# A change to a kernel

A Trainium2 kernel in raw Bass. Each change is traced through the code before it is run; then its result is given, and at the end why.

## The inputs

From the reference program:

~~~python
kernel_name = 'mk_adaln_attn_ffn_d1_seqx_r8_0cfcb1'
~~~

The reference program's inputs, by name, type and shape:

~~~text
x: float32 [8, 128, 128]
cond_1024: float32 [8, 128]
L0_cond_Wx: float32 [128, 128]
L0_cond_Wh: float32 [128, 128]
L0_cond_b: float32 [128]
L0_attn_latent_w: float32 [128, 36]
L0_attn_latent_b: float32 [36]
L0_attn_Wd_w: float32 [16, 128, 36]
L0_attn_Wd_b: float32 [16, 36]
L0_attn_out_w: float32 [576, 128]
L0_attn_out_b: float32 [128]
L0_cond2_conv_b: float32 [128]
L0_cond2_Wp: float32 [128, 128]
L0_cond2_bp: float32 [128]
L0_cond2_Ws: float32 [128, 64]
L0_cond2_bs: float32 [64]
L0_cond2_A_log: float32 [64]
L0_cond2_dt_log: float32 [64]
L0_cond2_Wo: float32 [64, 128]
L0_cond2_bo: float32 [128]
L0_ffn_Wqkv: float32 [6, 128, 3072]
L0_ffn_q_scale: float32 [6, 64]
L0_ffn_k_scale: float32 [6, 64]
L0_ffn_Wo: float32 [6, 1024, 128]
L0_ffn_ln_g: float32 [6, 128]
L0_ffn_ln_b: float32 [6, 128]
L0_ffn_W1: float32 [6, 128, 682]
L0_ffn_b1: float32 [6, 682]
L0_ffn_W2: float32 [6, 341, 128]
L0_ffn_b2: float32 [6, 128]
~~~

## The kernel

This version passes the check below. Parts that the changes do not touch are left out, as marked.

~~~python
from contextlib import ExitStack
import concourse.bass as bass
import numpy as np
from concourse import mybir
ALU = mybir.AluOpType
ACT = mybir.ActivationFunctionType
AX_X = mybir.AxisListType.X
F32 = mybir.dt.float32
BF16 = mybir.dt.bfloat16
F32R = mybir.dt.float32r
I32 = mybir.dt.int32
P = 128
NB = 8
T = 128
D = 128
MASKED = -1e30
AH, AL = 16, 36
ODD = 64
SN = 64
DEPTH, FH, FD, WIN = 6, 16, 64, 32
INNER = FH * FD
FI = 341
FI_CUTS = [(0, 128), (128, 256), (256, FI)]
HALF = FD // 2
UNITS = DEPTH * NB
PV_CUTS = [(0, 6), (6, 11), (11, 16)]
BANK = 512
TANH_CLAMP = 7.99881172180175781
TANH_SMALL = 0.0004
TANH_N = (-2.76076847742355e-16, 2.00018790482477e-13, -8.60467152213735e-11, 5.12229709037114e-08,
          1.48572235717979e-05, 6.37261928875436e-04, 4.89352455891786e-03)
TANH_Q = (1.19825839466702e-06, 1.18534705686654e-04, 2.26843463243900e-03, 4.89352518554385e-03)
# ... lines 33 to 39 stand in the diff
    inv_freq = (1.0 / 10000.0 ** (half / FD)).astype(np.float32)
    t = np.arange(T, dtype=np.float32)
    freqs = t[:, None] * inv_freq[None, :]
    base = ((half + 0.4 * FD) / (1.4 * FD)).astype(np.float32)
    power = (t - T // 2) / np.float32(WIN // 2)
    scale = (base[None, :] ** power[:, None]).astype(np.float32)
    cos, sin = np.cos(freqs), np.sin(freqs)
    rot = [np.concatenate(a, 1) for a in (
        (cos * scale, cos * scale), (sin * scale, -sin * scale),
        (cos / scale, cos / scale), (sin / scale, -sin / scale))]
    i, j = np.arange(T)[:, None], np.arange(T)[None, :]
    causal = np.where(i >= j, 0.0, MASKED)
    window = np.where((i < j) | (i > j + WIN), MASKED, 0.0)
    shift = (j == i + 1).astype(np.float32)
# ... lines 54 to 59 stand in the diff
def heads_of(tile, n, d=FD):
    return tile.rearrange("p (h d) -> p h d", d=d)
def program(nc, A, out):
    ctx = ExitStack()
    with ctx:
        def sb(name, shape, dt=F32):
            return ctx.enter_context(nc.sbuf_tensor(name, shape, dt))
        def sem(name):
# ... lines 68 to 73 stand in the diff
        masks = sb("masks", [P, 2, BANK], BF16)
        rope = sb("rope", [P, 4, FD])
        x_tok = sb("x_tok", [P, NB, D])
        wx = sb("wx", [D, D])
        wh = sb("wh", [D, D])
        rnn_b = sb("rnn_b", [D, 1])
        ones_row = sb("ones_row", [P, D])
# ... lines 81 to 97 left out
        o_w = sb("o_w", [P, 2, INNER // P, D])
# ... lines 99 to 106 left out
        hT = sb("hT", [D, T + 1, NB])
        xT = sb("xT", [D, T + 1, NB])
        X1 = sb("X1", [P, NB, D])
        X = sb("X", [P, NB, D])
# ... lines 111 to 117 left out
        qT = sb("qT", [P, 8, T])
        kT = sb("kT", [P, 8, T])
# ... lines 120 to 156 left out
        hgT = sb("hgT", [P, 3, T])
        o_fin = sb("o_fin", [P, NB, D])
        w_part = sb("w_part", [P, 2, 2, D], F32R)
        h_now = sb("h_now", [P, NB])
# ... lines 161 to 166 stand in the diff
        f_now = sb("f_now", [P, 2 * NB])
        f_part = sb("f_part", [P, 2 * NB, 2])
        z_sq = sb("z_sq", [P, 2 * NB])
        z_neg = sb("z_neg", [P, 2 * NB])
        z_part = sb("z_part", [P, 2 * NB, 2])
        f_term = sb("f_term", [P, 2 * NB, 5])
        f_tmp = sb("f_tmp", [P, 8, 2 * NB])
        q_term = sb("q_term", [P, NB, 5])
# ... lines 175 to 180 stand in the diff
        adds = [[qkv_w[:, n, 1536 * m:1536 * m + 1536].rearrange("p (n i c) -> p n i c", n=NB, c=3)
                 for m in range(2)] for n in range(2)]
        trace = o_w[:].rearrange("p a k c -> p (a k c)")[:, 0:1536].rearrange("p (n i) -> p n i", n=NB)
        in_x = sem("in_x")
# ... lines 185 to 188 left out
        in_w = sem("in_w")
        stored = sem("stored")
        pool_up = sem("pool_up")
        ones_ready = sem("ones_ready")
        xT_pe = sem("xT_pe")
        xT_sb = sem("xT_sb")
# ... lines 195 to 198 left out
        rnn_const = sem("rnn_const")
        w_split = sem("w_split")
        rnn_op = sem("rnn_op")
        h_ready = sem("h_ready")
        split_done = [sem("split_h"), sem("split_x")]
# ... lines 204 to 210 stand in the diff
        rest_placed = [sem("rest_placed_h"), sem("rest_placed_x")]
        sum_placed = [sem("sum_placed_h"), sem("sum_placed_x")]
        a_q = sem("a_q")
        a_qT = sem("a_qT")
# ... lines 215 to 298 left out
        def value(eng, x):
            return x if isinstance(x, int) else eng.snap(x)
        def place(eng, unit):
            return value(eng, unit % NB), value(eng, unit // NB), value(eng, (unit // NB) % 2)
        def one(tile, n):
            return tile[:, n] if isinstance(n, int) else tile[:, bass.ds(n, 1)].rearrange(
                "p a n -> p (a n)")
        def column(name):
            return A[name].rearrange("(p a) -> p a", a=1)
        def over_rows(ap, n):
            return ap.rearrange("(a n) -> a n", a=1).to_broadcast([P, n])
        @block.sync
        def _(sp):
# ... lines 312 to 317 stand in the diff
            sp.dma_start(masks32[:], A["masks"]).then_inc(in_const, 16)
            sp.dma_start(shift[:], A["shift"]).then_inc(in_const, 16)
            sp.dma_start(rope[:], A["rope"]).then_inc(in_const, 16)
            for n, name in enumerate(("L0_ffn_q_scale", "L0_ffn_k_scale")):
                sp.dma_start(qk_scale[:, n].rearrange("p l d -> p (l d)"),
                             over_rows(A[name].rearrange("l d -> (l d)"), DEPTH * FD)).then_inc(in_const, 16)
            sp.dma_start(wp[:], A["L0_cond2_Wp"]).then_inc(in_const, 16)
            sp.dma_start(conv_b[:], column("L0_cond2_conv_b")).then_inc(in_const, 16)
            sp.dma_start(bp[:], column("L0_cond2_bp")).then_inc(in_const, 16)
            sp.wait_ge(pool_up, 1)
            for at in (0, ODD):
                sp.dma_start(latw[:, at:at + AL], A["L0_attn_latent_w"]).then_inc(in_att, 16)
                sp.dma_start(latb[at:at + AL, :], column("L0_attn_latent_b")).then_inc(in_att, 16)
                sp.dma_start(wd[:, :, at:at + AL],
                             A["L0_attn_Wd_w"].rearrange("(j o) c l -> o c j l", o=2)[at // ODD]).then_inc(in_att, 16)
                sp.dma_start(wdb[at:at + AL, :], A["L0_attn_Wd_b"].rearrange("(j o) l -> o l j", o=2)[at // ODD],
                             allow_slow_non_contiguous=True).then_inc(in_att, 16)
            sp.dma_start(outw[:, 0:4, :], A["L0_attn_out_w"][0:512, :].rearrange("(k p) c -> p k c", p=P)).then_inc(
                in_att, 16)
            sp.dma_start(outw[0:64, 4, :], A["L0_attn_out_w"][512:576, :]).then_inc(in_att, 16)
            sp.dma_start(outb[:], over_rows(A["L0_attn_out_b"], D)).then_inc(in_att, 16)
            sp.dma_start(ws[:], A["L0_cond2_Ws"]).then_inc(in_gate, 16)
            sp.dma_start(bs[:], column("L0_cond2_bs")).then_inc(in_gate, 16)
            sp.dma_start(wo2[:], A["L0_cond2_Wo"]).then_inc(in_gate, 16)
            sp.dma_start(bo2[:], over_rows(A["L0_cond2_bo"], D)).then_inc(in_gate, 16)
            sp.dma_start(gate_z[:, NB * T:NB * T + 1], column("L0_cond2_A_log")).then_inc(in_gate, 16)
            sp.dma_start(gate_z[:, NB * T + 1:NB * T + 2], column("L0_cond2_dt_log")).then_inc(in_gate, 16)
            for src, dst in (("L0_ffn_ln_g", ln_g), ("L0_ffn_ln_b", ln_b)):
                sp.dma_start(dst[:], A[src].rearrange("l c -> c l"), allow_slow_non_contiguous=True).then_inc(in_gate, 16)
            def load_layer(layer, half):
                def row(name):
                    return A[name][bass.ds(layer, 1)]
                for dst, src in (
# ... lines 351 to 353 left out
                    (b1[:, half], row("L0_ffn_b1").to_broadcast([P, 2 * FI])),
                    (w2[:, half, 0:2], row("L0_ffn_W2")[:, 0:256].rearrange("a (k p) c -> p (a k) c", p=P)),
                    (w2[0:FI - 256, half, 2], row("L0_ffn_W2")[:, 256:FI].rearrange("a p c -> p (a c)")),
                    (b2[:, half], row("L0_ffn_b2").to_broadcast([P, D])),
                ):
# ... lines 359 to 365 stand in the diff
            for layer in range(2, DEPTH):
                sp.wait_ge(in_w, LAYER_LOADS * layer)
                sp.wait_ge(x_ready, NB * layer)
                load_layer(layer, layer % 2)
            sp.wait_ge(fin_ready, 1)
            sp.dma_start(out.rearrange("b t c -> t b c"), o_fin[:]).then_inc(stored, 16)
            sp.wait_ge(stored, 16)
        @block.gpsimd
        def _(pool):
# ... lines 375 to 377 left out
            pool.memset(offset[:, 1:2], OFFSET).then_inc(rnn_const, 1)
            pool.wait_ge(rnn_const, 1)
            for r, c in enumerate(TANH_N):
                pool.memset(coef[:, r, 0:NB], c)
            for r, c in enumerate(TANH_Q):
                pool.memset(coef[:, r + len(TANH_N) - len(TANH_Q), NB:2 * NB], c)
            for n in range(2):
                pool.memset(guess[n][:, :, 0:1], OFFSET)
            pool.memset(f_tmp[:], 0.0).then_inc(rnn_const, 1)
            pool.memset(wd[:], 0.0)
            pool.memset(latw[:], 0.0)
            pool.memset(wdb[:], 0.0)
            pool.memset(latb[:], 0.0)
# ... lines 391 to 397 stand in the diff
            pool.memset(eps[:], 1e-5)
            pool.memset(x1T[:], 0.0)
            pool.memset(xsT[:], 0.0)
            pool.memset(decay[:], 1.0).then_inc(pool_up, 1)
            pool.wait_ge(pool_up, 2)
            pool.memset(decay[:, :, 0:1], 0.0)
            for layer in range(DEPTH):
                for n in range(2):
                    pool.tensor_tensor(rope_l[:, layer, 2 * n:2 * n + 2, :], rope[:, 2 * n:2 * n + 2, :],
                                       qk_scale[:, n, layer, :].unsqueeze(1).to_broadcast([P, 2, FD]), ALU.mult)
# ... lines 408 to 442 stand in the diff
                               ALU.add).then_inc(pool_up, 1)
            def keep(i, par, new, mid, old, ahead):
                if mid:
# ... lines 446 to 448 left out
            def slot(i, par, new, score, mid, old, ahead):
                def link(ins, semaphore, count):
                    ins.then_inc(semaphore, 1)
                    pool.wait_ge(semaphore, count)
                i = value(pool, i)
                def chunk(c):
# ... lines 455 to 457 left out
                    o, c_, s_ = (r.rearrange("p (h s d) -> p h s d", s=2, d=HALF)
                                 for r in (qk[:, c, :], rot_c[:, c % 2, :], rot_s[:, c % 2, :]))
                    pool.tensor_tensor(o, c_, s_[:, :, ::-1, :], ALU.add).then_inc(rot_sum, 1)
                    heads_summed = value(pool, four + (c + 1))
                    pool.wait_ge(pool_up, 1)
# ... lines 463 to 467 left out
                    pool.tensor_tensor(heads_of(qk[:, c, :], 8), heads_of(qk[:, c, :], 8),
                                       rs[:, c, :].unsqueeze(2).to_broadcast([P, 8, FD]),
                                       ALU.mult).then_inc(qk_ready, 1)
                def norm():
# ... lines 472 to 475 left out
                    pool.tensor_tensor(xmb[:, par, :], xm[:, par, :], one(b2, half), ALU.add).then_inc(xmb_ready, 1)
# ... lines 477 to 484 left out
        @block.scalar
        def _(act):
            act.wait_ge(xT_pe, 2)
# ... lines 488 to 510 stand in the diff
                two = value(act, 2 * i)
                def exp(n, sub):
                    act.wait_ge(a_sub, sub)
                    act.activation(prob[:, 1024 * n:1024 * n + 1024], prob[:, 1024 * n:1024 * n + 1024], ACT.Exp,
                                   scale=float(D // AH) ** -0.5).then_inc(a_exp, 1)
# ... lines 516 to 518 left out
                if new:
                    act.wait_ge(a_kv, i + 1)
                    act.activation(kvT[:, par, :], bank[0:ODD + AL, 7, 0:T], ACT.Identity, bias=latb[:],
                                   scale=1.0).then_inc(a_kvT, 1)
# ... lines 523 to 538 left out
                if old:
# ... lines 540 to 543 left out
                    act.activation(one(gate_c, b), bank[SN:2 * SN, 0, 0:T], ACT.Tanh, bias=bpc[SN:2 * SN, :],
                                   scale=1.0).then_inc(g_pre, 1)
                if mid:
                    act.wait_ge(a_zT, two - 1)
                    act.copy(attT[:, 0:3, :], heads_of(bank[:, 4, 0:3 * T], 3, T)).then_inc(a_zTe, 1)
                    act.wait_ge(a_zT, two)
# ... lines 550 to 557 left out
            act.activation(gate_e[:], gate_e[:], ACT.Exp, scale=-1.0).then_inc(g_a, 1)
            act.wait_ge(g_a, 2)
            act.activation(gate_e[:], gate_e[:], ACT.Ln, bias=1.0).then_inc(g_a, 1)
# ... lines 561 to 567 left out
            def slot(i, par, new, score, mid, old, ahead):
                i = value(act, i)
                four = value(act, 4 * i)
                two = value(act, 2 * i)
# ... lines 572 to 581 left out
                def exp(n, sub):
                    act.wait_ge(s_sub, sub)
                    act.activation(prob[:, 1024 * n:1024 * n + 1024], prob[:, 1024 * n:1024 * n + 1024], ACT.Exp,
                                   scale=8.0).then_inc(s_exp, 1)
# ... lines 586 to 588 left out
                def turned(c):
                    act.wait_ge(qkT_ready, four + (c - 3))
                    dst = (qT, kT)[c % 2]
# ... lines 592 to 600 left out
                if old:
                    layer = place(act, i - 3)[1]
                    act.wait_ge(xnT_ready, i - 2)
                    act.activation(xnT[:], bank[:, 6, 0:T], ACT.Identity, scale=ln_g[:, bass.ds(layer, 1)],
                                   bias=ln_b[:, bass.ds(layer, 1)]).then_inc(xnT_copied, 1)
# ... lines 606 to 621 left out
                act.wait_ge(warm_ready, two + 1)
# ... lines 623 to 630 left out
                if mid:
                    for c in (0, 1):
                        act.wait_ge(attT_ready, two + (c - 3))
# ... lines 634 to 642 left out
                act.wait_ge(warm_ready, two + 2)
# ... lines 644 to 646 left out
            act.copy(warm[:], eye[:, 0:2]).then_inc(warm_ready, 1)
# ... lines 648 to 650 left out
        def _(dve):
            dve.memset(ones_row[:], 1.0).then_inc(ones_ready, 1)
            dve.wait_ge(xT_pe, 1)
# ... lines 654 to 660 stand in the diff
                count[0] += 1
                ins.then_inc(rnn_op, 1)
                return count[0]
            def after(n):
                dve.wait_ge(rnn_op, n)
            def upper(dst, src):
                return step(dve.tensor_scalar(dst.bitcast(I32), src.bitcast(I32), UPPER, None, ALU.bitwise_and))
            def tt(dst, a, b, op):
# ... lines 669 to 737 stand in the diff
                                                    op1=ALU.max))
                after(n_x)
                twice = xc.unsqueeze(1).to_broadcast([P, 2, NB])
                n_z = tt(z_sq[:].rearrange("p (a n) -> p a n", a=2), twice, twice, ALU.mult)
                after(n_m)
                step(dve.tensor_scalar(big, mag, TANH_SMALL, None, ALU.is_ge))
                n_l = step(dve.tensor_scalar(low, mag, TANH_SMALL, None, ALU.is_lt))
                after(n_z)
                n_u = upper(z_part[:, :, 0], z_sq[:])
                step(dve.tensor_scalar(z_neg[:], z_sq[:], -1.0, None, ALU.mult))
                after(n_u)
                n_v = tt(z_part[:, :, 1], z_sq[:], z_part[:, :, 0], ALU.subtract)
                after(n_l)
# ... lines 751 to 757 stand in the diff
                after(tt(q_term[:, :, 0], xc, f_now[:, 0:NB], ALU.mult))
                n_nq = step(dve.scalar_tensor_tensor(out=nq, in0=q_term[:, :, 0], scalar=-1.0, in1=rc, op0=ALU.mult,
                                                     op1=ALU.mult))
                n_q0 = tt(q0, q_term[:, :, 0], rc, ALU.mult)
                n_dl = tt(q_part[:, :, 1], den, q_part[:, :, 0], ALU.subtract)
                after(n_nq)
                n_h = upper(f_part[:, 0:NB, 0], nq)
                after(n_h)
                n_h = tt(f_part[:, 0:NB, 1], nq, f_part[:, 0:NB, 0], ALU.subtract)
                after(n_h)
                n_t = tt(q_term[:, :, 1:5].rearrange("p n (a b) -> p n a b", b=2),
                         f_part[:, 0:NB].unsqueeze(3).to_broadcast([P, NB, 2, 2]),
                         q_part[:].unsqueeze(2).to_broadcast([P, NB, 2, 2]), ALU.mult)
                after(n_t)
                n_t = step(dve.tensor_reduce(res, q_term[:], AX_X, ALU.add))
                after(n_t)
                n_t = tt(mag, res, rc, ALU.mult)
                after(n_t)
                n_t = tt(q, q0, mag, ALU.add)
# ... lines 777 to 785 stand in the diff
                after(upper(w_upper, w[:]))
                dve.tensor_copy(w_part[:, n, 0], w_upper)
# ... lines 788 to 817 stand in the diff
                dve.tensor_reduce(mx[:, n, :], scores, AX_X, ALU.max).then_inc(done_max, 1)
                dve.wait_ge(done_max, count + 1)
                dve.tensor_tensor(prob[:, 1024 * n:1024 * n + 1024].rearrange("p (h t) -> p h t", t=T), scores,
                                  mx[:, n, :].unsqueeze(2).to_broadcast([P, 8, T]), ALU.subtract).then_inc(done_sub, 1)
            def latent(i, par, new, mid, old, ahead):
                i = value(dve, i)
                if new:
                    for c in (0, 1):
                        dve.wait_ge(a_q, 2 * i + (c + 1))
                        dve.tensor_tensor(qT[0:ODD + AL, 4 * c:4 * c + 4, :], heads_of(bank[0:ODD + AL, c, :], 4, T),
                                          wdb[:, 4 * c:4 * c + 4].unsqueeze(2).to_broadcast([ODD + AL, 4, T]),
                                          ALU.add).then_inc(a_qT, 1)
                    maxima(0, a_s, a_mx, a_sub, 2 * i)
                if mid:
                    for c in (0, 1):
# ... lines 833 to 837 left out
                        dve.tensor_tensor(att[:, 8 * c * AL:8 * (c + 1) * AL].rearrange("p (h d) -> p h d", d=AL),
                                          y[:, :, 0:AL], rd.unsqueeze(2).to_broadcast([P, 8, AL]),
                                          ALU.mult).then_inc(a_norm, 1)
                if new:
                    maxima(1, a_s, a_mx, a_sub, 2 * i + 1)
                if mid:
# ... lines 844 to 847 left out
                    dve.tensor_tensor(x1s[:, 1 - par, :], bank[:, 6, 0:D], one(x_tok, j), ALU.add).then_inc(a_x1, 1)
            dve.wait_ge(in_att, IN_ATT)
            dve.wait_ge(pool_up, 3)
            slots(dve, NB, 3, latent)
            last = [0]
            def link(ins):
                last[0] += 1
                ins.then_inc(g_v, 1)
                dve.wait_ge(g_v, last[0])
# ... lines 857 to 871 left out
            for c in (0, 1):
                dve.wait_ge(g_out, c + 1)
                dve.tensor_tensor(X[:, 4 * c:4 * c + 4, :], heads_of(bank[:, c, :], 4, D),
                                  bo2[:].unsqueeze(1).to_broadcast([P, 4, D]), ALU.add).then_inc(x_ready, NB // 2)
            def slot(i, par, new, score, mid, old, ahead):
# ... lines 877 to 881 left out
                def rotate(c):
# ... lines 883 to 886 left out
                    for n, dst in ((0, rot_c), (1, rot_s)):
                        table = rope_l[:, bass.ds(layer, 1), 2 * (c % 2) + n, :]
                        ins = dve.tensor_tensor(heads_of(dst[:, c % 2, :], 8), head, table.to_broadcast([P, 8, FD]),
# ... lines 890 to 892 left out
                def normalise(c):
# ... lines 894 to 900 left out
                    dve.tensor_tensor(heads_of(att[:, a * FD:b * FD], b - a), o[:, :, 0:FD],
                                      rd.unsqueeze(2).to_broadcast([P, b - a, FD]), ALU.mult).then_inc(att_ready, 1)
# ... lines 903 to 917 left out
                if old:
                    batch_k, _, half_k = place(dve, i - 3)
                    bias = one(b1, half_k)
                    count = value(dve, 2 * i - 5)
                    dve.wait_ge(hg_ready, count)
                    dve.tensor_tensor(gate_in[:], bank[:, 7, 0:FI], bias[:, FI:2 * FI], ALU.add).then_inc(gate_ready, 1)
                    dve.wait_ge(hg_ready, count + 1)
                    dve.tensor_tensor(val[:], bank[:, 6, 0:FI], bias[:, 0:FI], ALU.add).then_inc(val_ready, 1)
                if old:
                    dve.wait_ge(val_ready, i - 2)
                    dve.wait_ge(gelu_ready, i - 2)
                    dve.tensor_tensor(hg[:], val[:], gate_g[:], ALU.mult).then_inc(mul_ready, 1)
                if mid:
                    mine = xm[:, par, :]
                    dve.wait_ge(o_ready, i - 1)
                    dve.tensor_tensor(mine, bank[:, 6, 0:D], one(X, place(dve, i - 2)[0]), ALU.add).then_inc(xm_ready, 1)
# ... lines 934 to 940 left out
                if old:
                    dve.wait_ge(y_ready, i - 2)
                    dve.wait_ge(xmb_ready, i - 2)
                    dve.tensor_tensor(one(X, batch_k), bank[:, 7, 0:D], xmb[:, 1 - par, :], ALU.add).then_inc(x_ready, 1)
                if mid:
                    dve.wait_ge(rstd_ready, i - 1)
                    dve.tensor_scalar(xn[:, 0:64], mine[:, 0:64], mv[:, 0:1], rstd[:, 1:2], ALU.subtract, ALU.mult)
                    dve.tensor_scalar(xn[:, 64:128], bank[:, 6, 0:64], mv[:, 0:1], rstd[:, 1:2], ALU.subtract,
                                      ALU.mult).then_inc(xn_ready, 1)
            slots(dve, UNITS, 4, slot)
            dve.wait_ge(a_kept, NB)
            dve.wait_ge(x_ready, NB + UNITS)
# ... lines 953 to 959 stand in the diff
                ins.then_inc(xT_pe, 1)
            pe.transpose(bank[:, 2, 0:NB], cond[:], eye[0:NB, 0:NB]).then_inc(cond_pe, 1)
            pe.wait_ge(in_const, IN_CONST)
            pe.matmul(bank[:, 3, 0:1], wp[:], conv_b[:], start=True, stop=True).then_inc(bp_pe, 1)
            def times(bnk, n, w, d, half, start, stop):
# ... lines 965 to 980 stand in the diff
                    times(at, n, 0, 1, half, False, False)
                    times(at, n, 1, 0, half, False, False)
                    times(at, n, 1, 1, half, False, True).then_inc(rest_ready[n], 1)
            pe.wait_ge(w_split, 2)
# ... lines 985 to 1005 stand in the diff
                ins.then_inc(done, 1)
            def prob_block(h):
                return 1024 * (h // 8) + 512 * (h % 2) + P * (h % 8 // 2)
            def probs_transposed(c, done):
                for m in range(4):
                    at = prob_block(4 * c + m)
                    ins = pe.transpose(bank[:, 4 + c % 2, m * T:(m + 1) * T], prob[:, at:at + P], eye[:])
                ins.then_inc(done, 1)
# ... lines 1014 to 1016 left out
            def scores(n, q, k, width, done):
                for m in range(4):
                    for odd in (0, 1):
                        rows = slice(64 * odd, 64 * odd + width)
                        ins = pe.matmul(bank[:, 2 + odd, m * T:(m + 1) * T], q[rows, 4 * n + m, :], k(rows, 4 * n + m),
                                        start=False, stop=True, skip_group_check=True)
                ins.then_inc(done, 1)
            def latent(i, par, new, mid, old, ahead):
# ... lines 1025 to 1027 left out
                two = value(pe, 2 * i)
                def probs(c):
                    pe.wait_ge(a_exp, two + (c // 2 - 1))
                    if c >= 2:
                        pe.wait_ge(a_pTe, four + (c - 5))
                    elif old:
                        pe.wait_ge(a_zTe, two + (c - 3))
                    probs_transposed(c, a_pT)
                def all_scores(n):
                    if n == 1 or mid:
                        pe.wait_ge(a_sub, two + n)
                    mask(0)
                    pe.wait_ge(a_qT, two + (n + 1))
                    scores(n, qT, lambda rows, m: kvT[rows, par, :], AL, a_s)
                if new:
# ... lines 1043 to 1046 left out
                    for c in (0, 1):
                        if mid:
                            pe.wait_ge(a_qT, two + (c - 1))
                        if c == 0 and later:
                            pe.wait_ge(g_pre, i - 2)
                        for m in range(4):
                            ins = pe.matmul(bank[0:ODD + AL, c, m * T:(m + 1) * T], wd[:, 4 * c + m, :], hb,
                                            start=True, stop=True)
                        ins.then_inc(a_q, 1)
                    pe.wait_ge(a_kvT, i + 1)
                    pe.transpose(bank[:, 7, T:T + ODD + AL], kvT[:, par, :], eye[0:ODD + AL, 0:ODD + AL]).then_inc(
# ... lines 1058 to 1071 left out
                if mid:
# ... lines 1073 to 1076 left out
                    for c in (0, 1):
                        for h in range(8):
                            ins = pe.matmul(bank[:, 6 + c, h * (AL + 1):(h + 1) * (AL + 1)], probT[:, 8 * c + h, :],
# ... lines 1080 to 1097 left out
                if mid:
                    pe.wait_ge(a_zTe, two)
                    for m in range(5):
                        rows = slice(0, P if m < 4 else 64)
                        ins = pe.matmul(bank[:, 6, 0:D], attT[rows, m, :], outw[rows, m, :], start=(m == 0), stop=(m == 4))
# ... lines 1103 to 1111 left out
            for half in range(2):
                for b in range(4):
                    ins = pe.matmul(bank[:, half, b * D:(b + 1) * D], gate_c[:, 4 * half + b, :], wo2[:],
# ... lines 1115 to 1119 left out
            def slot(i, par, new, score, mid, old, ahead):
                first = isinstance(i, int) and i <= 3
                i = value(pe, i)
                four = value(pe, 4 * i)
                two = value(pe, 2 * i)
# ... lines 1125 to 1129 left out
                def project(c):
                    at = (0, INNER, BANK, INNER + BANK, 2 * INNER, 2 * INNER + BANK)[c]
# ... lines 1132 to 1163 left out
                def values(c):
# ... lines 1165 to 1174 left out
                    for h in range(a, b):
                        ins = pe.matmul(bank[:, 6 + c % 2, (h - a) * (FD + 1):(h - a + 1) * (FD + 1)],
# ... lines 1177 to 1191 left out
                def attention_out():
# ... lines 1193 to 1196 left out
                    for m in range(8):
                        ins = pe.matmul(bank[:, 6, 0:D], attT[:, m, :], wo_j[:, :, m, :].rearrange("p a n -> p (a n)"),
                                        start=(m == 0), stop=(m == 7))
                    ins.then_inc(o_ready, 1)
                def turn_hidden():
                    pe.wait_ge(mul_ready, i - 2)
                    for m, (a, b) in enumerate(FI_CUTS):
                        ins = pe.transpose(bank[0:b - a, 7, m * T:(m + 1) * T], hg[:, a:b], eye[:])
                    ins.then_inc(hgT_ready, 1)
                def narrow():
                    pe.wait_ge(hgT_copied, i - 2)
                    for m, (a, b) in enumerate(FI_CUTS):
                        ins = pe.matmul(bank[:, 7, 0:D], hgT[0:b - a, m, :],
# ... lines 1210 to 1293 left out
~~~

## The check

Each version is built for the chip and then run in the instruction-level simulator with its race detector on. The run must end, and the outputs must be finite and agree with the reference within bounds. A version can fail by a data race, a semaphore race, a deadlock, NaN or inf, wrong values, a read of memory that it has not written, or a refusal by the build. The simulator fills memory that was never written with NaN and refuses most reads of bytes that still belong to an earlier tile. The race detector takes semaphore waits and drains, with what follows from them, as order. Queue order serves between TensorE's matmuls and transposes, except in the row-tile case below; on another engine it does not order a compute instruction's write after an earlier compute instruction's read, whatever the distance. It also counts as data races, when nothing orders them, two engines on one PSUM bank and 32-partition quadrant, reads included; two matmuls from different row tiles of one tiling mode into one bank and quadrant; and two Pool instructions in which different Q7 cores both read or both write the same 16 partitions, the cores being counted from each operand's start partition. A wait on an engine's compute instruction covers its earlier compute instructions. Most reads of SBUF or PSUM bytes last written under another tensor's name are refused, padding included.

## Change 1, to the kernel above

~~~diff
--- before.py
+++ after.py
@@ -33,7 +33,9 @@
 TANH_ROUNDS = len(TANH_N) - 1
 ORDERED_ROUNDS = 4
 UPPER = -4096
-OFFSET = 24.0
+X_DIFF = (1, 2)
+X_SCAN = {4: (0, 2), 5: (2, 4), 6: (4, 8)}
+OFFSET = 12.0
 PAIRS = 64
 def constants():
     half = np.arange(0, FD, 2, dtype=np.float32)
@@ -54,6 +56,7 @@
     return {
         "rope": np.stack(rot, 1).astype(np.float32),
         "eye": np.eye(P, dtype=np.float32),
+        "upto": (i <= j).astype(np.float32),
         "shift": shift,
         "masks": np.stack([np.tile(causal, (1, 4)), np.tile(window, (1, 4))], 1).astype(np.float32),
     }
@@ -68,6 +71,7 @@
             return ctx.enter_context(nc.semaphore(name))
         bank = ctx.enter_context(nc.psum_tensor("bank", [P, 8, BANK], F32))
         eye = sb("eye", [P, P])
+        upto = sb("upto", [P, P])
         eye16 = sb("eye16", [P, P], BF16)
         shift = sb("shift", [P, P])
         masks32 = sb("masks32", [P, 2, BANK])
@@ -161,6 +165,7 @@
         part = sb("part", [P, 2, 2, NB])
         xw = sb("xw", [P, NB])
         sum_m = sb("sum_m", [P, NB])
+        sum_x = sb("sum_x", [P, NB])
         pre = sb("pre", [P, NB])
         offset = sb("offset", [P, 2])
         coef = sb("coef", [P, 1 + TANH_ROUNDS, 2 * NB])
@@ -175,6 +180,7 @@
         q_part = sb("q_part", [P, NB, 2])
         q_tmp = sb("q_tmp", [P, 10, NB])
         diag = [tile[:] for tile in diag_tiles]
+        tri = [tile[:] for tile in (qT, kT)]
         guess = [tile[:, 0:NB * (D + 1)].rearrange("p (n k) -> p n k", k=D + 1)
                  for tile in (w1[:].rearrange("p a n -> p (a n)"), b1[:].rearrange("p a n -> p (a n)"))]
         diff = [qk[:, 2 * n:2 * n + 2, :].rearrange("p a (n k) -> p (a n) k", k=D) for n in range(2)]
@@ -204,7 +210,9 @@
         diag_upper = [sem("diag_upper_h"), sem("diag_upper_x")]
         diag_lower = [sem("diag_lower_h"), sem("diag_lower_x")]
         diag_half = sem("diag_half_h")
-        term_ready = [sem("term_h"), sem("term_x")]
+        tri_ready = [sem("tri_h"), sem("tri_x")]
+        sum_ready = [sem("sum_h"), sem("sum_x")]
+        h_static = sem("h_static")
         guessed = [sem("guessed_h"), sem("guessed_x")]
         diff_ready = [sem("diff_h"), sem("diff_x")]
         rest_ready = [sem("rest_h"), sem("rest_x")]
@@ -312,6 +320,7 @@
             sp.dma_start(x_tok[:], A["x"].rearrange("b t c -> t b c")).then_inc(in_x, 16)
             sp.dma_start(eye[:], A["eye"]).then_inc(in_x, 16)
             sp.dma_start(cond[:], A["cond_1024"]).then_inc(in_x, 16)
+            sp.dma_start(upto[:], A["upto"]).then_inc(in_x, 16)
             sp.dma_start(wx[:], A["L0_cond_Wx"]).then_inc(in_rnn, 16)
             sp.dma_start(wh[:], A["L0_cond_Wh"]).then_inc(in_rnn, 16)
             sp.dma_start(rnn_b[:], column("L0_cond_b")).then_inc(in_rnn, 16)
@@ -359,7 +368,7 @@
                     sp.dma_start(dst, src).then_inc(in_w, 16)
             sp.wait_ge(h_ready, T + 1)
             sp.wait_ge(rest_placed[1], 2 * T + 2)
-            sp.wait_ge(sum_placed[1], T + 1)
+            sp.wait_ge(sum_placed[1], 2 * T + 2)
             load_layer(0, 0)
             sp.wait_ge(in_w, LAYER_LOADS)
             load_layer(1, 1)
@@ -391,7 +400,7 @@
             pool.memset(kv_aug[:], 1.0).then_inc(pool_up, 1)
             pool.wait_ge(in_const, IN_CONST)
             pool.tensor_copy(masks[:], masks32[:])
-            pool.wait_ge(in_x, 48)
+            pool.wait_ge(in_x, 64)
             pool.tensor_copy(eye16[:], eye[:])
             pool.memset(v_aug[:], 1.0)
             pool.memset(halfs[:], -0.5)
@@ -408,35 +417,37 @@
             pool.wait_ge(cond_ready, 1)
             for k in range(NB):
                 pool.tensor_scalar(conv_w[:, k, :], wp[:], condT[:, k:k + 1], None, ALU.mult)
-            def lower(n, a, b):
-                return pool.tensor_tensor(diag[n][:, 1, a:b, :], eye[:].unsqueeze(1).to_broadcast([P, b - a, D]),
-                                          part[:, n, 1, a:b].unsqueeze(2).to_broadcast([P, b - a, D]), ALU.mult)
-            def place_sums(n):
-                for m, (dst, odd, sign) in enumerate((((1, 0), 0, 1.0), ((0, 1), 0, -1.0), ((0, 2), 1, 1.0),
-                                                      ((1, 2), 1, -1.0))):
-                    src = guess[n][:, :, 1:].rearrange("p n (i c) -> p n i c", c=2)[:, :, :, odd]
-                    ins = pool.tensor_scalar(adds[n][dst[0]][:, :, :, dst[1]], src, sign, -sign * OFFSET,
-                                             ALU.mult, ALU.add)
-                ins.then_inc(sum_placed[n], 1)
-            pool.wait_ge(split_done[1], 1)
-            lower(1, 0, NB).then_inc(diag_lower[1], 1)
-            pool.wait_ge(guessed[1], 1)
-            place_sums(1)
+            def triangle(n, src):
+                for half in range(2):
+                    rows = slice(4 * half, 4 * half + 4)
+                    pool.tensor_tensor(tri[n][:, rows, :], upto[:].unsqueeze(1).to_broadcast([P, 4, D]),
+                                       src[:, rows].unsqueeze(2).to_broadcast([P, 4, D]), ALU.mult).then_inc(
+                        tri_ready[n], 1)
+            def place_sums(n, counts):
+                for half in range(2):
+                    rows = slice(4 * half, 4 * half + 4)
+                    pool.wait_ge(pool_up, 1)
+                    pool.wait_ge(guessed[n], counts[half])
+                    for side, place_, odd, sign in ((1, 0, 0, 1.0), (0, 1, 0, -1.0), (0, 2, 1, 1.0), (1, 2, 1, -1.0)):
+                        src = guess[n][:, rows, 1:].rearrange("p n (i c) -> p n i c", c=2)[:, :, :, odd]
+                        ins = pool.tensor_scalar(adds[n][side][:, rows, :, place_], src, sign, -sign * OFFSET,
+                                                 ALU.mult, ALU.add)
+                    ins.then_inc(sum_placed[n], 1)
+            def at_step(m):
+                return xT[:, bass.ds(m, 1), :].rearrange("p a n -> p (a n)")
+            pool.wait_ge(in_x, 64)
+            pool.wait_ge(xT_sb, 2)
+            triangle(1, xT[:, 0, :])
+            place_sums(1, (1, 2))
             with pool.Fori(0, T) as t:
-                done = value(pool, t + 1)
-                ahead_ = value(pool, t + 2)
-                pool.wait_ge(split_done[0], done)
-                lower(0, 0, NB // 2).then_inc(diag_lower[0], 1)
-                pool.wait_ge(split_done[1], ahead_)
-                lower(1, 0, NB).then_inc(diag_lower[1], 1)
-                parts_used = value(pool, t + 1)
-                pool.wait_ge(pool_up, 1)
-                pool.wait_ge(guessed[0], parts_used)
-                place_sums(0)
-                next_used = value(pool, t + 2)
-                pool.wait_ge(pool_up, 1)
-                pool.wait_ge(guessed[1], next_used)
-                place_sums(1)
+                this, two = value(pool, t + 1), value(pool, 2 * t)
+                counts = [value(pool, two + n) for n in (1, 2, 3, 4)]
+                pool.wait_ge(h_static, this)
+                triangle(0, h_now[:])
+                pool.wait_ge(guessed[1], counts[1])
+                triangle(1, at_step(this))
+                place_sums(0, counts[0:2])
+                place_sums(1, counts[2:4])
             pool.wait_ge(in_att, IN_ATT)
             pool.wait_ge(xT_pe, 2)
             pool.tensor_tensor(x_tok[:], x_tok[:], outb[:].unsqueeze(1).to_broadcast([P, NB, D]),
@@ -488,23 +499,40 @@
             act.copy(xT[:, 0:T, 4:8].rearrange("c t b -> c b t"), heads_of(bank[:, 1, :], 4, T)).then_inc(xT_sb, 1)
             act.wait_ge(bp_pe, 1)
             act.activation(bpc[:], bank[:, 3, 0:1], ACT.Identity, bias=bp[:], scale=1.0).then_inc(bpc_ready, 1)
-            def place_rests(n, count):
+            def lower(n, a, b):
+                for m in range(a, b):
+                    ins = act.activation(diag[n][:, 1, m, :], eye[:], ACT.Copy, scale=part[:, n, 1, m:m + 1])
+                ins.then_inc(diag_lower[n], 1)
+            def take_sums(n, counts):
                 for half in range(2):
-                    act.wait_ge(rest_ready[n], count + (half + 1))
+                    act.wait_ge(sum_ready[n], counts[half])
+                    act.activation(guess[n][:, 4 * half:4 * half + 4, 1:],
+                                   bank[:, 4 * n + half, :].rearrange("p (n k) -> p n k", k=D), ACT.Identity,
+                                   bias=offset[:, 1:2], scale=1.0).then_inc(guessed[n], 1)
+            def place_rests(n, counts):
+                for half in range(2):
+                    act.wait_ge(rest_ready[n], counts[half])
                     src = bank[:, 4 * n + 2 + half, :].rearrange("p (n i c) -> p n i c", n=4, c=2)
                     rows = slice(4 * half, 4 * half + 4)
                     act.copy(adds[n][0][:, rows, :, 0], src[:, :, :, 0])
                     act.copy(adds[n][1][:, rows, :, 1], src[:, :, :, 1]).then_inc(rest_placed[n], 1)
-            act.wait_ge(in_x, 48)
-            place_rests(1, 0)
+            act.wait_ge(in_x, 64)
+            act.wait_ge(rnn_const, 2)
+            act.wait_ge(split_done[1], 1)
+            lower(1, 0, NB)
+            take_sums(1, (1, 2))
+            place_rests(1, (1, 2))
             with act.Fori(0, T) as t:
                 two = value(act, 2 * t)
+                counts = [value(act, two + n) for n in (1, 2, 3, 4)]
                 act.wait_ge(split_done[0], value(act, t + 1))
-                for n in range(NB // 2, NB):
-                    ins = act.activation(diag[0][:, 1, n, :], eye[:], ACT.Copy, scale=part[:, 0, 1, n:n + 1])
-                ins.then_inc(diag_half, 1)
-                place_rests(0, two)
-                place_rests(1, value(act, 2 * t + 2))
+                lower(0, 0, NB // 2)
+                take_sums(0, counts[0:2])
+                place_rests(0, counts[0:2])
+                act.wait_ge(split_done[1], value(act, t + 2))
+                lower(1, 0, NB)
+                take_sums(1, counts[2:4])
+                place_rests(1, counts[2:4])
             def latent(i, par, new, mid, old, ahead):
                 i = value(act, i)
                 four = value(act, 4 * i)
@@ -654,7 +682,7 @@
             dve.tensor_copy(xT[:, 0:T, 0:4].rearrange("c t b -> c b t"), heads_of(bank[:, 0, :], 4, T)).then_inc(xT_sb, 1)
             dve.wait_ge(cond_pe, 1)
             dve.tensor_copy(condT[:], bank[:, 2, 0:NB]).then_inc(cond_ready, 1)
-            dve.tensor_copy(h_now[:], bank[:, 2, 0:NB])
+            dve.tensor_copy(h_now[:], bank[:, 2, 0:NB]).then_inc(h_static, 1)
             dve.tensor_copy(hT[:, 0, :], bank[:, 2, 0:NB]).then_inc(h_ready, 1)
             count = [0]
             def step(ins):
@@ -669,69 +697,67 @@
                 return step(dve.tensor_tensor(dst, a, b, op))
             def split(n, src):
                 after(upper(part[:, n, 0, :], src))
-                ins = dve.tensor_tensor(part[:, n, 1, :], src, part[:, n, 0, :], ALU.subtract)
-                ins.then_inc(split_done[n], 1)
+                dve.tensor_tensor(part[:, n, 1, :], src, part[:, n, 0, :], ALU.subtract).then_inc(split_done[n], 1)
                 dve.tensor_tensor(diag[n][:, 0], eye[:].unsqueeze(1).to_broadcast([P, NB, D]),
                                   part[:, n, 0, :].unsqueeze(2).to_broadcast([P, NB, D]), ALU.mult).then_inc(
                     diag_upper[n], 1)
-            def first_scan(n, ready):
-                for half in range(2):
-                    dve.wait_ge(term_ready[n], ready + (half + 1))
-                    for b in range(4):
-                        ins = dve.tensor_tensor_scan(guess[n][:, 4 * half + b, 1:], ones_row[:],
-                                                     bank[:, 4 * n + half, b * D:(b + 1) * D], OFFSET, ALU.mult, ALU.add)
-                ins.then_inc(guessed[n], 1)
-                dve.wait_ge(guessed[n], value(dve, ready // 2 + 1) if isinstance(ready, int) else first_count[n])
-                dve.tensor_tensor(diff[n], guess[n][:, :, 0:D], guess[n][:, :, 1:], ALU.subtract).then_inc(
-                    diff_ready[n], 1)
-            def second_scan(n, dst, rests, sums):
-                dve.wait_ge(rest_placed[n], rests)
-                dve.wait_ge(sum_placed[n], sums)
-                for b in range(NB):
-                    last = step(dve.tensor_tensor_scan(
-                        trace[:, b, :], adds[n][0][:, b].rearrange("p i c -> p (i c)"),
-                        adds[n][1][:, b].rearrange("p i c -> p (i c)"), 0.0, ALU.add, ALU.add))
-                after(last)
+            def difference(n, half, halves):
+                rows = slice(4 * half, 4 * half + 4)
+                dve.wait_ge(guessed[n], halves)
+                dve.tensor_tensor(diff[n][:, rows, :], guess[n][:, rows, 0:D], guess[n][:, rows, 1:],
+                                  ALU.subtract).then_inc(diff_ready[n], 1)
+            def scan(n, a, b):
+                for m in range(a, b):
+                    step(dve.tensor_tensor_scan(
+                        trace[:, m, :], adds[n][0][:, m].rearrange("p i c -> p (i c)"),
+                        adds[n][1][:, m].rearrange("p i c -> p (i c)"), 0.0, ALU.add, ALU.add))
+            def placed(n, halves):
+                dve.wait_ge(rest_placed[n], halves)
+                dve.wait_ge(sum_placed[n], halves)
+            def total(n, dst):
+                after(count[0])
                 return step(dve.scalar_tensor_tensor(out=dst, in0=guess[n][:, :, D], scalar=-OFFSET,
                                                      in1=trace[:, :, 3 * PAIRS - 1], op0=ALU.add, op1=ALU.add))
-            def fused(r, now):
-                p, s_, b_, a_, db, da, rr, e = (f_tmp[:, n, :] for n in range(8))
+            def with_bias():
+                after(total(1, sum_x[:]))
+                return step(dve.tensor_scalar(xw[:], sum_x[:], rnn_b[:], None, ALU.add))
+            def fused(r, now, between):
+                np_, s_, b_, a_, da, db, rr, e = (f_tmp[:, n, :] for n in range(8))
                 c = coef[:, r, :]
+                n_p = tt(f_term[:, :, 0], now, z_neg[:], ALU.mult)
                 n_hi = upper(f_part[:, :, 0], now)
-                n_p = tt(p, now, z_sq[:], ALU.mult)
-                n_0 = tt(f_term[:, :, 0], now, z_neg[:], ALU.mult)
+                after(n_p)
+                n_s = tt(s_, c, f_term[:, :, 0], ALU.subtract)
                 after(n_hi)
                 n_lo = tt(f_part[:, :, 1], now, f_part[:, :, 0], ALU.subtract)
-                after(n_p)
-                n_s = tt(s_, p, c, ALU.add)
+                after(n_s)
+                if r <= ORDERED_ROUNDS:
+                    n_b = tt(b_, s_, c, ALU.subtract)
+                else:
+                    n_b = tt(b_, s_, f_term[:, :, 0], ALU.add)
                 after(n_lo)
                 n_t = tt(f_term[:, :, 1:5].rearrange("p n (a b) -> p n a b", b=2),
                          f_part[:].unsqueeze(3).to_broadcast([P, 2 * NB, 2, 2]),
                          z_part[:].unsqueeze(2).to_broadcast([P, 2 * NB, 2, 2]), ALU.mult)
-                after(n_s)
+                after(n_b)
                 if r <= ORDERED_ROUNDS:
-                    n_b = tt(b_, s_, c, ALU.subtract)
-                    after(max(n_t, n_0))
-                    n_e = step(dve.tensor_reduce(e, f_term[:], AX_X, ALU.add))
-                    after(n_b)
-                    n_r = tt(rr, p, b_, ALU.subtract)
+                    tt(rr, b_, f_term[:, :, 0], ALU.add)
                 else:
-                    n_b = tt(b_, s_, p, ALU.subtract)
-                    after(max(n_t, n_0))
-                    n_e = step(dve.tensor_reduce(e, f_term[:], AX_X, ALU.add))
-                    after(n_b)
                     n_a = tt(a_, s_, b_, ALU.subtract)
-                    n_db = tt(db, c, b_, ALU.subtract)
+                    tt(db, b_, c, ALU.subtract)
+                after(n_t)
+                n_e = step(dve.tensor_reduce(e, f_term[:], AX_X, ALU.add))
+                if r > ORDERED_ROUNDS:
                     after(n_a)
-                    n_da = tt(da, p, a_, ALU.subtract)
+                    n_da = tt(da, f_term[:, :, 0], a_, ALU.add)
                     after(n_da)
-                    n_r = tt(rr, da, db, ALU.add)
-                after(n_r)
-                n_r = tt(p, rr, e, ALU.add)
-                after(n_r)
-                n_f = tt(f_now[:], s_, p, ALU.add)
-                after(n_f)
-            def tanh():
+                    n_e = tt(rr, da, db, ALU.add)
+                if between is not None:
+                    between(r)
+                after(n_e)
+                after(tt(np_, e, rr, ALU.subtract))
+                after(tt(f_now[:], s_, np_, ALU.add))
+            def tanh(between):
                 xc, mag, big, small_x, rc, q0, nq, res, q, low = (q_tmp[:, n, :] for n in range(10))
                 n_x = step(dve.tensor_scalar(xc, pre[:], TANH_CLAMP, -TANH_CLAMP, ALU.min, ALU.max))
                 n_m = step(dve.scalar_tensor_tensor(out=mag, in0=pre[:], scalar=-1.0, in1=pre[:], op0=ALU.mult,
@@ -751,7 +777,7 @@
                 tt(small_x, low, pre[:], ALU.mult)
                 after(n_v)
                 for r in range(1, TANH_ROUNDS + 1):
-                    fused(r, coef[:, 0, :] if r == 1 else f_now[:])
+                    fused(r, coef[:, 0, :] if r == 1 else f_now[:], between)
                 den = f_now[:, NB:2 * NB]
                 n_rc = step(dve.reciprocal(rc, den))
                 upper(q_part[:, :, 0], den)
@@ -777,9 +803,9 @@
                 after(n_t)
                 n_t = tt(nq, q, big, ALU.mult)
                 after(n_t)
-                return tt(h_now[:], nq, small_x, ALU.add)
+                dve.tensor_tensor(h_now[:], nq, small_x, ALU.add).then_inc(h_static, 1)
             dve.wait_ge(rnn_const, 2)
-            dve.wait_ge(in_x, 48)
+            dve.wait_ge(in_x, 64)
             dve.wait_ge(in_rnn, 48)
             for n, w in enumerate((wh, wx)):
                 w_upper = diff[n][:, 0, :]
@@ -788,30 +814,47 @@
                 dve.tensor_tensor(w_part[:, n, 1], w[:], w_upper, ALU.subtract).then_inc(w_split, 1)
             dve.wait_ge(xT_sb, 2)
             split(1, xT[:, 0, :])
-            first_scan(1, 0)
-            after(count[0])
+            for half in range(2):
+                difference(1, half, half + 1)
+            placed(1, 2)
+            scan(1, 0, NB)
+            after(with_bias())
             dve.sem_clear(rnn_op)
             def at_step(m):
                 return xT[:, bass.ds(m, 1), :].rearrange("p a n -> p (a n)")
-            first_count = [None, None]
             with dve.Fori(0, T) as t:
                 count[0] = 0
-                this, two, following = value(dve, t + 1), value(dve, 2 * t), value(dve, t + 2)
-                first_count[0], first_count[1] = this, following
+                this, two = value(dve, t + 1), value(dve, 2 * t)
+                counts = [value(dve, two + n) for n in (1, 2, 3, 4)]
+                dve.wait_ge(h_static, this)
                 split(0, h_now[:])
-                dve.wait_ge(rest_ready[1], value(dve, 2 * t + 2))
+                dve.wait_ge(split_done[0], this)
+                dve.tensor_tensor(diag[0][:, 1, NB // 2:NB, :], eye[:].unsqueeze(1).to_broadcast([P, NB // 2, D]),
+                                  part[:, 0, 1, NB // 2:NB].unsqueeze(2).to_broadcast([P, NB // 2, D]),
+                                  ALU.mult).then_inc(diag_half, 1)
                 split(1, at_step(this))
-                after(second_scan(1, sum_m[:], value(dve, 2 * t + 2), this))
-                n_xw = step(dve.tensor_scalar(xw[:], sum_m[:], rnn_b[:], None, ALU.add))
-                after(n_xw)
-                first_scan(0, two)
-                first_scan(1, value(dve, 2 * t + 2))
-                after(second_scan(0, sum_m[:], value(dve, 2 * t + 2), this))
+                for half in range(2):
+                    difference(0, half, counts[half])
+                for half in range(2):
+                    placed(0, counts[half])
+                    scan(0, 4 * half, 4 * half + 4)
+                after(total(0, sum_m[:]))
                 after(tt(pre[:], xw[:], sum_m[:], ALU.add))
-                last = tanh()
-                after(last)
+                def of_x(r):
+                    if r in X_DIFF:
+                        half = X_DIFF.index(r)
+                        difference(1, half, counts[2 + half])
+                    if r in X_SCAN:
+                        a, b = X_SCAN[r]
+                        for half in range(2):
+                            if a == 4 * half:
+                                placed(1, counts[2 + half])
+                        scan(1, a, b)
+                tanh(of_x)
+                dve.wait_ge(h_static, value(dve, t + 2))
+                dve.tensor_copy(hT[:, bass.ds(this, 1), :].rearrange("p a n -> p (a n)"), h_now[:]).then_inc(h_ready, 1)
+                after(with_bias())
                 dve.sem_clear(rnn_op)
-                dve.tensor_copy(hT[:, bass.ds(this, 1), :].rearrange("p a n -> p (a n)"), h_now[:]).then_inc(h_ready, 1)
             def maxima(n, ready, done_max, done_sub, count):
                 scores = bank[:, 2:4, :].rearrange("p a (h t) -> p (a h) t", t=T)
                 dve.wait_ge(ready, count + 1)
@@ -953,7 +996,7 @@
             dve.tensor_tensor(o_fin[:], X[:], X1[:], ALU.add).then_inc(fin_ready, 1)
         @block.tensor
         def _(pe):
-            pe.wait_ge(in_x, 48)
+            pe.wait_ge(in_x, 64)
             for half in range(2):
                 for b in range(4):
                     ins = pe.transpose(bank[:, half, b * T:(b + 1) * T], x_tok[:, 4 * half + b, :], eye[:])
@@ -965,16 +1008,16 @@
                 return pe.matmul(bank[:, bnk, :], w_part[:, n, w],
                                  diag[n][:, d, 4 * half:4 * half + 4, :].rearrange("p n k -> p (n k)"),
                                  start=start, stop=stop)
-            def terms(n):
+            def sums(n):
+                w = (wh, wx)[n]
                 for half in range(2):
-                    at = 4 * n + half
-                    times(at, n, 1, 0, half, True, False)
-                    times(at, n, 0, 1, half, False, False)
-                    times(at, n, 0, 0, half, False, True).then_inc(term_ready[n], 1)
-            def rests(n, count):
-                pe.wait_ge(diff_ready[n], count)
+                    pe.wait_ge(tri_ready[n], now[n][half])
+                    pe.matmul(bank[:, 4 * n + half, :], w[:], tri[n][:, 4 * half:4 * half + 4, :].rearrange("p n k -> p (n k)"),
+                              start=True, stop=True).then_inc(sum_ready[n], 1)
+            def rests(n):
                 for half in range(2):
                     at = 4 * n + 2 + half
+                    pe.wait_ge(diff_ready[n], now[n][half])
                     pe.matmul(bank[:, at, :], eye[:], diff[n][:, 4 * half:4 * half + 4, :].rearrange("p n k -> p (n k)"),
                               start=True, stop=False)
                     times(at, n, 0, 0, half, False, False)
@@ -985,21 +1028,24 @@
             pe.wait_ge(xT_sb, 2)
             pe.wait_ge(h_ready, 1)
             pe.wait_ge(bpc_ready, 1)
+            now = [None, (1, 2)]
+            sums(1)
             pe.wait_ge(diag_upper[1], 1)
             pe.wait_ge(diag_lower[1], 1)
-            terms(1)
-            rests(1, 1)
+            rests(1)
             with pe.Fori(0, T) as t:
-                this, following = value(pe, t + 1), value(pe, t + 2)
+                this, following, two = value(pe, t + 1), value(pe, t + 2), value(pe, 2 * t)
+                counts = [value(pe, two + n) for n in (1, 2, 3, 4)]
+                now = [counts[0:2], counts[2:4]]
+                sums(0)
                 pe.wait_ge(diag_upper[0], this)
                 pe.wait_ge(diag_lower[0], this)
                 pe.wait_ge(diag_half, this)
-                terms(0)
+                rests(0)
+                sums(1)
                 pe.wait_ge(diag_upper[1], following)
                 pe.wait_ge(diag_lower[1], following)
-                terms(1)
-                rests(0, this)
-                rests(1, following)
+                rests(1)
             def transposed(dst, src, cols, n, done):
                 for m in range(n):
                     ins = pe.transpose(dst[:, m * T:(m + 1) * T], src[:, cols + m * P:cols + (m + 1) * P], eye[:])
~~~

### Trace

1. Hunks in order.
- Constants: OFFSET 24 to 12, X_DIFF, X_SCAN.
- `upto` input, its SBUF tile and DMA on `in_x` (48 becomes 64).
- `sum_x` is added. `tri` views qT and kT.
- `term_ready` goes. `tri_ready`, `sum_ready` and `h_static` come.
- SP's wait on `sum_placed[1]` becomes 2T+2.
- Pool: `lower` goes, `triangle` comes, and `place_sums` works by halves.
- ACT: `lower`, `take_sums` (banks 4n+half to guess) and `place_rests`.
- DVE: `h_static` increments, `difference`, `scan`, `placed`, `total`, `with_bias`, a re-signed `fused`, `between`, and a new loop order with the hT copy before `with_bias`.
- PE: `sums` replaces `terms`, and rests wait by halves.

2. Is the triangle product the same prefix sum? `upto` is `i <= j`, so tri[c,n,k] = h[c,n] for c<=k. The matmul with lhsT = w gives the sum over c<=k of w[c,out]·h[c,n]. ACT adds `offset[:, 1:2]` = OFFSET. Column 0 of guess holds OFFSET from the memset, and ACT waits `rnn_const` 2. `diff` plus the exact products still gives the rest. The guess is only a reference value, since adds and total subtract the same OFFSET. Both operands are fp32, 512 columns into one bank: legal. wh and wx reach PE through `w_split` 2, which DVE raises after `in_rnn` 48.

3. `fused` signs. f_term0 = -p.
- Both branches: s = c - f_term0 = c + p.
- Ordered rounds: b = s - c, rr = b - p, the negative of the old rr.
- Other rounds: b = s - p, a = s - b, db = b - c, da = a - p, rr = da + db, again negated.
- np = e - rr restores the sign.

The waits: n_p before s, n_s before b, n_b before rr or a, n_t before the reduce, and n_e before np. In ordered rounds the rr write precedes the reduce, so the wait on n_e covers it. The arithmetic agrees.

4. Semaphore counts at t=0, 1 and 127. `guessed[0]` is awaited at 2t+1 and 2t+2: 1,2; 3,4; 255,256. `guessed[1]` starts with 2 and is then awaited at 2t+3 and 2t+4: 3,4; 5,6; 257,258. `sum_ready`, `rest_ready` and `diff_ready` match. `diag_lower[1]` is 1 before the loop and t+2 in it. `h_static` starts at 1, so the loop waits t+1 and, after tanh, t+2. SP's 2T+2 = 258 is reached.

5. Deadlock? PE runs sums(0), rests(0), sums(1), rests(1). ACT runs lower(0), take 0, rests 0, lower(1), take 1, rests 1. DVE issues split(0), the half diag, split(1), then the 0 differences, and difference(1) only inside tanh rounds 1 and 2. X_SCAN waits for half 0 in round 4 and half 1 in round 6, after their differences. Pool needs `guessed[1]` >= 2t+2, which belongs to the previous trip. No cycle appears.

6. Reuse of tri. Pool rewrites tri[1] after `guessed[1]` 2t+2, so the earlier matmul has completed. tri[0] is rewritten after `h_static` t+1, which follows the earlier `guessed[0]`. The banks of sums follow the same chain. Banks 6 and 7 are rewritten only after `diff_ready[1]`, which DVE gives after the previous `placed(1, ...)`. Ordered.

7. Can ACT overwrite guess[1] at trip t while `total(1)` of trip t-1 reads it? `h_static` alone would not cover this, since h_now is written before `total(1)`. ACT, however, first waits `split_done[1]` t+2. DVE issues that split after `after(with_bias())` of the previous trip. This suspicion closes inside the loop.

8. The same read at the loop's exit. The last DVE trip, t=127, ends:
 `dve.tensor_copy(hT[...], h_now[:]).then_inc(h_ready, 1)`
 `after(with_bias())`
`with_bias` runs `total(1, sum_x[:])`, which reads `guess[1][:, :, D]` and `trace[:, :, 3 * PAIRS - 1]`. guess[1] is a view of b1: elements 129m+128, so m=0..4 gives 128, 257, 386, 515, 644, all below 682 and thus in b1[:, 0]. trace is a view of o_w.

Who writes b1 next? SP does:
 `sp.wait_ge(h_ready, T + 1)`
 `sp.wait_ge(rest_placed[1], 2 * T + 2)`
 `sp.wait_ge(sum_placed[1], 2 * T + 2)`
 `load_layer(0, 0)`
`load_layer` contains `(b1[:, half], row("L0_ffn_b1")...)` with half 0. `h_ready` is 1 before the loop and reaches 129 when the last hT copy completes, and `total(1)` stands behind that copy on DVE. `rest_placed[1]` and `sum_placed[1]` reach 258 before DVE's scans in rounds 4 to 6 end, so earlier still. None of the three increments follows `total(1)`.

Does some other wait cover it? The `rnn_op` wait holds only DVE, and nothing returns from it to SP before the load. The DMA write of b1[:, 0] and DVE's read of the same bytes are therefore unordered. Before the change the hT copy stood last in the trip, after all of DVE's reads of guess and trace, so its `h_ready` covered them. The moved copy takes that cover away. The o_w load lies in left-out lines, but b1 is enough.

9. Remaining places. The scans of x are covered by waits later in tanh before `h_ready`, so qkv_w is safe. w_upper in diff[n] is overwritten only after `guessed`, which follows `w_split` 2. `sem_clear(rnn_op)` follows a wait for the last count. Pool's read of xT row T depends on a fill in lines not printed. The tensors grow by 544 bytes in all; the space total cannot be formed.

10. Weighing. Values and counts hold, and no deadlock is seen. The one fault is the last trip's `total(1)` against SP's load of b1, absent of order on every schedule, and a detector that works by semaphore order should report it. Its result xw is not used after the loop, so values would not reveal it. The forecast is a data race on b1 or o_w.

Verdict before the run: it fails with a data race (chance of passing: 6 in 100).

### Result

The version failed with a data race.

~~~text
RaceCondition: Single-core race (core 0)
WRITE(o_w) without proper synchronization with prior op READ(o_w) which is DVE instruction #15513, but this WRITE is only synchronized with DVE instructions through #15512. The current op is SDMA packets on HWDGE queue of SP (qSPDynamicHW) engines 0,1,2,3,4,5,6,7,8,9,10,11,12,13,14,15 (#35 on engine 0).
Prior Instruction I-1988 : DVE TensorScalarPtr wait:S[rnn_op]>=108 out=[dt.float32@sum_x_set:[[8, 128], [1, 8]]] in=[dt.float32@b1_set+128:[[1364, 128], [129, 8]], -12, dt.float32@o_w_set+191:[[2048, 128], [192, 8]]] op0=AluOpType.add reverse0=False op1=AluOpType.add reverse1=False apply_transpose=False is_tensor_scalar_addr=False is_scalar_tensor_tensor=True is_tensor_tensor_scan=False negate_second_output=False  update:S[rnn_op]++1
Current Instruction I-91 :  SP DMACopy out=[dt.float32@o_w_set:[[2048, 128], [128, 8], [1, 128]]] in=[dt.float32@in_L0_ffn_Wo_set:[[128, 128], [16384, 8], [1, 128]]] queue=qSPDynamicHW mode=Copy oob_is_err=True cce_op=AluOpType.bypass single_packet=False ant_dge_precooked=True  update:S[in_w]+=16
~~~

## Trying a fix

Step 8 found this: DVE #15513 is the last `total(1, sum_x[:])`, reading b1_set and o_w_set; SP's layer-0 load overwrites o_w, ordered only through #15512. The repair makes the final `h_ready` follow `total(1)`, covering b1 and o_w together.

~~~diff
--- before.py
+++ after.py
@@ -853,7 +853,7 @@
                 tanh(of_x)
                 dve.wait_ge(h_static, value(dve, t + 2))
-                dve.tensor_copy(hT[:, bass.ds(this, 1), :].rearrange("p a n -> p (a n)"), h_now[:]).then_inc(h_ready, 1)
                 after(with_bias())
                 dve.sem_clear(rnn_op)
+                dve.tensor_copy(hT[:, bass.ds(this, 1), :].rearrange("p a n -> p (a n)"), h_now[:]).then_inc(h_ready, 1)
             def maxima(n, ready, done_max, done_sub, count):
                 scores = bank[:, 2:4, :].rearrange("p a (h t) -> p (a h) t", t=T)
~~~

The copy is issued after the wait for the bias add, so `h_ready` at T + 1 covers `total(1)` and SP's load follows it. The count stays 129 and no engine needs `h_ready` inside the loop, so no cycle arises. The copy's read of `h_now` is covered by the next trip's `rnn_op` waits. What remains is a second fault hidden by this one, such as a bank or tile reused in left-out lines after the loop, which seems less likely than a pass. Chance of passing: 86 in 100.

The patched version passed the check.

The pass confirms that `h_ready` raised behind `total(1)` orders SP's load, and shows no second fault in the check; it was not run on a chip. The patch cures the missing order. It gives up the copy's place ahead of `with_bias` in all 128 trips, where only the last needs it. Another place is after the loop: an increment by DVE that SP awaits before `load_layer(0, 0)`.

## Why change 1 failed

The check's rule decides: a semaphore wait on an engine's compute instruction covers it and the engine's earlier compute instructions, not later ones. Before the change the `h_ready` increment stood behind `after(last)` and so behind every read of the views by DVE. The order is missing on a chip as well, yet the last trip's `sum_x` is read only to form `xw`, that `xw` has no later reader in the printed code, and a read does not alter the DMA's data.

The trace in hindsight. Step 8 decided it: it finds that "None of the three increments follows `total(1)`". It worked the case on `b1` and named `o_w` as the other candidate, whose load then rested on left-out lines; the message settles that this load exists. Step 9's doubt about row T of xT was already settled by the failing run: SP's load waits for `sum_placed[1]` at 2T + 2, which Pool raises behind that read. The patched version passed with that read in place, so the check finds no fault in it. Step 7 rightly separated middle trips, where `split_done[1]` at t + 2 orders the read, from the exit.

To carry over. When an increment that releases a buffer to another engine is moved ahead of other work in a loop, check each trip whose count releases the buffer, here the last: list every read and write of that buffer, through each view, that now stands behind the increment, even when its result is never used. Each needs another order before the other engine's write.
